# Moving the routing scratch (transposed logits and lane one-hots) to another weight staging slot, with the first-pass weight loads released earlier

A Trainium2 kernel in raw Bass, reviewed for correctness before it was run.

## The reference

~~~python
import numpy as np
import jax
import jax.numpy as jnp
def _softmax(x, axis=-1):
    return jax.nn.softmax(x, axis=axis)
def _gelu(x):
    return jax.nn.gelu(x, approximate=True)
def _silu(x):
    return jax.nn.silu(x)
def _sigmoid(x):
    return jax.nn.sigmoid(x)
def _layernorm(x, axis=-1, eps=1e-05):
    m = jnp.mean(x, axis=axis, keepdims=True)
    v = jnp.var(x, axis=axis, keepdims=True)
    return (x - m) / jnp.sqrt(v + eps)
def _scatter_add(tgt, idx, src, axis=0):
    return tgt.at[idx].add(src)
def _segment_sum(src, seg, n):
    return jax.ops.segment_sum(src, seg, n)
kernel_name = 'mk_prb_d1_jaxref_r8_002e7b'
def setup_inputs(seed: int=0):
    np.random.seed(seed)
    _w = jnp.asarray
    def _L0_attn_setup():
        import jax, jax.numpy as jnp
        import numpy as np
        D_MODEL = 512
        N_Q = 32
        N_KV = 8
        HD = 128
        SLIDE = 64
        def _gqa_swa_attention(q, k, v, slide):
            B, Hq, N, D = q.shape
            Hkv = k.shape[1]
            G = Hq // Hkv
            qg = q.reshape(B, Hkv, G, N, D)
            scale = 1.0 / jnp.sqrt(jnp.asarray(D, q.dtype))
            s = jnp.einsum('bhgnd,bhmd->bhgnm', qg, k) * scale
            i = jnp.arange(N)[:, None]
            j = jnp.arange(N)[None, :]
            mask = j <= i
            if slide > 0:
                mask = mask & (i - j < slide)
            s = jnp.where(mask[None, None, None], s, jnp.asarray(-jnp.inf, s.dtype))
            p = jax.nn.softmax(s, axis=-1)
            o = jnp.einsum('bhgnm,bhmd->bhgnd', p, v)
            return o.reshape(B, Hq, N, D)
        key = jax.random.key(seed)
        ks = jax.random.split(key, 5)
        std = 0.01
        x = jax.random.normal(ks[0], (2, 256, D_MODEL), dtype=jnp.float32)
        wq = jax.random.normal(ks[1], (N_Q * HD, D_MODEL), dtype=jnp.float32) * std
        wk = jax.random.normal(ks[2], (N_KV * HD, D_MODEL), dtype=jnp.float32) * std
        wv = jax.random.normal(ks[3], (N_KV * HD, D_MODEL), dtype=jnp.float32) * std
        wo = jax.random.normal(ks[4], (D_MODEL, N_Q * HD), dtype=jnp.float32) * std
        return {'x': x, 'wq': wq, 'wk': wk, 'wv': wv, 'wo': wo}
    _L0_attn_in = _L0_attn_setup()
    def _L0_ffn_setup():
        import jax, jax.numpy as jnp
        import numpy as np
        TOP_K = 2
        key = jax.random.key(seed)
        k0, k1, k2 = jax.random.split(key, 3)
        B, S, D, H, E = (4, 256, 512, 512, 8)
        sc = 1.0 / np.sqrt(D).astype(np.float32)
        x = jax.random.normal(k0, (B, S, D), dtype=jnp.float32)
        W_gate = jax.random.normal(k1, (D, E), dtype=jnp.float32) * sc
        b_gate = jnp.zeros((E,), dtype=jnp.float32)
        W_e = jax.random.normal(k2, (E, D, H), dtype=jnp.float32) * sc
        b_e = jnp.zeros((E, H), dtype=jnp.float32)
        return {'x': x, 'W_gate': W_gate, 'b_gate': b_gate, 'W_e': W_e, 'b_e': b_e}
    _L0_ffn_in = _L0_ffn_setup()
    _d = {'L0_attn_x': _L0_attn_in['x'], 'L0_attn_wq': _L0_attn_in['wq'], 'L0_attn_wk': _L0_attn_in['wk'], 'L0_attn_wv': _L0_attn_in['wv'], 'L0_attn_wo': _L0_attn_in['wo'], 'L0_ffn_W_gate': _L0_ffn_in['W_gate'], 'L0_ffn_b_gate': _L0_ffn_in['b_gate'], 'L0_ffn_W_e': _L0_ffn_in['W_e'], 'L0_ffn_b_e': _L0_ffn_in['b_e']}
    _x0 = _d['L0_attn_x']
    _d['L0_attn_x'] = jax.random.normal(jax.random.fold_in(jax.random.key(seed), 1), (2, 512, 512), dtype=_x0.dtype)
    del _x0
    return _d
def reference(L0_attn_x, L0_attn_wq, L0_attn_wk, L0_attn_wv, L0_attn_wo, L0_ffn_W_gate, L0_ffn_b_gate, L0_ffn_W_e, L0_ffn_b_e):
    def _L0_attn_ref(x, wq, wk, wv, wo):
        import jax, jax.numpy as jnp
        import numpy as np
        D_MODEL = 512
        N_Q = 32
        N_KV = 8
        HD = 128
        SLIDE = 64
        def _gqa_swa_attention(q, k, v, slide):
            B, Hq, N, D = q.shape
            Hkv = k.shape[1]
            G = Hq // Hkv
            qg = q.reshape(B, Hkv, G, N, D)
            scale = 1.0 / jnp.sqrt(jnp.asarray(D, q.dtype))
            s = jnp.einsum('bhgnd,bhmd->bhgnm', qg, k) * scale
            i = jnp.arange(N)[:, None]
            j = jnp.arange(N)[None, :]
            mask = j <= i
            if slide > 0:
                mask = mask & (i - j < slide)
            s = jnp.where(mask[None, None, None], s, jnp.asarray(-jnp.inf, s.dtype))
            p = jax.nn.softmax(s, axis=-1)
            o = jnp.einsum('bhgnm,bhmd->bhgnd', p, v)
            return o.reshape(B, Hq, N, D)
        B, N, _ = x.shape
        q = (x @ wq.T).reshape(B, N, N_Q, HD).transpose(0, 2, 1, 3)
        k = (x @ wk.T).reshape(B, N, N_KV, HD).transpose(0, 2, 1, 3)
        v = (x @ wv.T).reshape(B, N, N_KV, HD).transpose(0, 2, 1, 3)
        o = _gqa_swa_attention(q, k, v, SLIDE)
        o = o.transpose(0, 2, 1, 3).reshape(B, N, N_Q * HD)
        return o @ wo.T
    def _L0_ffn_ref(x, W_gate, b_gate, W_e, b_e):
        import jax, jax.numpy as jnp
        import numpy as np
        TOP_K = 2
        logits = x @ W_gate + b_gate
        _, top_idx = jax.lax.top_k(logits, TOP_K)
        y_all = jax.nn.relu(jnp.einsum('bsd,edh->bseh', x, W_e) + b_e)
        y = jnp.take_along_axis(y_all, top_idx[..., None], axis=2)
        return y.mean(axis=2)
    x = L0_attn_x
    xn = _layernorm(x, axis=-1)
    x = x + _L0_attn_ref(xn, L0_attn_wq, L0_attn_wk, L0_attn_wv, L0_attn_wo) + _L0_ffn_ref(xn, L0_ffn_W_gate, L0_ffn_b_gate, L0_ffn_W_e, L0_ffn_b_e)
    return x
_drawn_inputs = setup_inputs
def setup_inputs(seed=0):
    import zlib
    import numpy as np
    out = dict(_drawn_inputs(seed))
    spreads = {'L0_ffn_b_gate': (0.0, 0.1), 'L0_ffn_b_e': (0.0, 0.1)}
    factors = {'L0_attn_wq': 8.0, 'L0_attn_wk': 8.0, 'L0_attn_wv': 3.003, 'L0_attn_wo': 2.969}
    for name, (base, spread) in spreads.items():
        noise = np.random.default_rng([zlib.crc32(name.encode()), seed]).standard_normal(out[name].shape)
        drawn = base * np.exp(spread * noise) if base else spread * noise
        out[name] = jnp.asarray(drawn.astype(out[name].dtype))
    for name, factor in factors.items():
        out[name] = (out[name] * factor).astype(out[name].dtype)
    return out
~~~

## The kernel before

This version passed the check below.

Parts that the change does not touch are left out, as marked.

~~~python
import concourse.bass as bass
from concourse import mybir
from contextlib import ExitStack
P = 128
NB, NTOK, DM = 2, 512, 512
ROWS = NB * NTOK
T = ROWS // P
TB = NTOK // P
KC = DM // P
HD = 128
HG = 4
G = 8
E = 8
W = 64
NJ = NTOK // W
KCOLS = W + NTOK
MT = 2 * ROWS // P + E - 1
MP = -(-MT // G)
ML = MT - (G - 1) * MP
NEG = -3.0e38
EPS = 1e-5
ITEM = [("k", 0), ("v", 0), ("t", 0), ("q", 0), ("q", 1), ("q", 2), ("q", 3)]
NI = len(ITEM)
HI_COUNT = [sum(k != "v" for k, _ in ITEM[:i + 1]) for i in range(NI)]
NH = HI_COUNT[-1]
STEPS = T + 2
ITEMS = {0: [(1, 2), (1, 3)], 1: [(1, 4), (1, 5)], 3: [(1, 6)],
         5: [(2, 0), (2, 1)], 6: [(2, 2), (2, 3)], 7: [(2, 4)], 8: [(2, 5), (2, 6)], 9: [(3, 0), (3, 1)]}
ITEM_AHEAD = (0, 1)
OUT_AHEAD = (0, 1)
X_EARLY = (1,)
Y_AHEAD = (2,)
X_STEP = {1: 0, 3: 1, 5: 2}
Y_STEP = {2: 0, 4: 1, 7: 2}
XG_BUF = [0, 1, 0]
CHUNKS = ["e0a", "e0b", "o0", "o1", "e1a", "e1b", "kv", "q0", "q1", "e2a", "e2b"]
SLOT = {"e0a": 0, "e0b": 1, "o0": 2, "o1": 3, "e1a": 0, "e1b": 1, "kv": 2, "q0": 3, "q1": 0, "e2a": 1, "e2b": 2}
FIRST = ["kv", "q0", "q1"]
NC, NF = len(CHUNKS), len(FIRST)
SUM_FIRST = [6, 7]
WARM = 40
FREE = 1
def chunks_of(last):
    return [c for c in CHUNKS if not (last and (c in FIRST or c in ("e2a", "e2b")))]
def tile_at(steps, step, last):
    c = steps.get(step)
    return None if c is None or (last and c >= ML) else c
def split_count(g, name, last=False):
    return NF + g * NC + chunks_of(last).index(name) + 1
def arrived(g, name, last=False):
    slot = SLOT[name]
    ahead = sum(SLOT[c] == slot for c in FIRST)
    a_pass = sum(SLOT[c] == slot for c in CHUNKS)
    order = chunks_of(last)
    return 16 * ahead + g * (16 * a_pass) + 16 * sum(SLOT[c] == slot for c in order[:order.index(name) + 1])
def build(nc, x, wq, wkv, wo, wg, bg, we, be, out):
    fp32, f32r, bf16 = mybir.dt.float32, mybir.dt.float32r, mybir.dt.bfloat16
    u32, i32 = mybir.dt.uint32, mybir.dt.int32
    ALU = mybir.AluOpType
    ACT = mybir.ActivationFunctionType
    AX = mybir.AxisListType
    SCALE = float(HD) ** -0.5
    xn_rows = nc.dram_tensor("xn_rows", (ROWS + P, DM), fp32, kind="Internal").ap()
    y_rows = nc.dram_tensor("y_rows", (ROWS + P, DM), fp32, kind="Internal").ap()
    NZ = 3
    ctx = ExitStack()
    with ctx:
        def sb(name, shape, dt=fp32):
            return ctx.enter_context(nc.sbuf_tensor(name, shape, dt))
        def pair(name, shape):
            return sb(name + "_hi", shape, f32r), sb(name + "_lo", shape, f32r)
        def sem(name):
            return ctx.enter_context(nc.semaphore(name))
        xT = pair("xT", [P, KC, ROWS])
        w_kv = pair("w_kv", [P, 2, KC, P])
        w_q = pair("w_q", [P, HG, KC, P])
        w_o = pair("w_o", [P, HG, DM])
        w_e = pair("w_e", [P, KC, DM])
        stage = sb("stage", [P, 4, 1024])
        kT_both = sb("kT", [P, 2, NB, KCOLS], f32r)
        kT = kT_both[:, 0, :, :], kT_both[:, 1, :, :]
        vT = sb("vT", [P, NTOK])
        v_both = sb("v", [P, NB, 2, TB, 2, HD], f32r)
        v = v_both[:, :, 0, :, :, :], v_both[:, :, 1, :, :, :]
        qT = pair("qT", [P, NB, NJ, HG, W])
        ring = sb("ring", [P, 4, DM])
        pr = ring[:, 0:2, :].rearrange("p b (c n) -> p b c n", c=4)
        xg = ring[:, 2:4, :]
        pT = pair("pT", [P, 2, HG, W])
        oT = pair("oT", [P, HG, P])
        xgT = pair("xgT", [P, KC, P])
        acc = sb("acc", [P, T, DM])
        y = sb("y", [P, DM])
        be_b = sb("be_b", [P, DM])
        ident = sb("ident", [P, P])
        mask = sb("mask", [P, 2, P])
        nmax = sb("nmax", [P, 2, 4])
        rsum = sb("rsum", [P, 2, 4])
        rinv = sb("rinv", [P, 4])
        carry = sb("carry", [P, 3 * MP + 1])
        stats = be_b[:, 192:240].rearrange("p (t n) -> p t n", n=6)
        mv = sb("mv", [P, T, 2])
        ve, sd, rs, tmp = (sb(n, [P, T]) for n in ("ve", "sd", "rs", "tmp"))
        wg_f = be_b[:, 320:352].rearrange("p (k e) -> p k e", e=E)
        bg_b = sb("bg_b", [P, E])
        fold = sb("fold", [P, E])
        below = sb("below", [P, P], bf16)
        ones = sb("ones", [P, P], bf16)
        member = sb("member", [P, T, E], bf16)
        iota_e = sb("iota_e", [P, E])
        iota_t = sb("iota_t", [P, MT])
        steps = sb("steps", [P, 8])
        before = be_b[:, 256:320].rearrange("p (e f) -> p e f", f=E)
        lg = be_b[:, 0:64].rearrange("p (t e) -> p t e", e=E)
        top = be_b[:, 64:128].rearrange("p (t n) -> p t n", n=8)
        topi = be_b[:, 128:192].bitcast(u32).rearrange("p (t n) -> p t n", n=8)
        topf = sb("topf", [P, T, 2])
        tiles_e, tile0, tile1 = (sb(n, [P, E]) for n in ("tiles_e", "tile0", "tile1"))
        expert_f = sb("expert_f", [P, MT])
        expert = sb("expert", [P, MT], i32)
        rank, rtile, rfull, pos, in_tile, off = (sb(n, [P, 2 * T]) for n in
                                                 ("rank", "rtile", "rfull", "pos", "in_tile", "off"))
        base_t = sb("base_t", [P, 2 * T])
        lane = sb("lane", [P, 1])
        lane_rows = sb("lane_rows", [P, 1])
        slot_token = sb("slot_token", [P, MT], u32)
        idx = [sb(f"idx{c}", [P, 1], u32) for c in range(MP)]
        scratch = ring[:, :, :].rearrange("p b n -> p (b n)")
        is_top = scratch[:, 0:128].rearrange("p (a e) -> p a e", e=E)
        prod = scratch[:, 128:256].rearrange("p (a e) -> p a e", e=E)
        cmp_q = scratch[:, 256:368].rearrange("p (a j) -> p a j", j=7)
        cmp_n = scratch[:, 384:448].rearrange("p (e j) -> p e j", j=8)
        prod_e = scratch[:, 448:512].rearrange("p (e f) -> p e f", f=E)
        cmp_t = scratch[:, 512:512 + MT * E].rearrange("p (i e) -> p i e", e=E)
        prod2 = scratch[:, 704:832].rearrange("p (a e) -> p a e", e=E)
        is_tile = scratch[:, 1024:1024 + 2 * T * MT].rearrange("p (a i) -> p a i", i=MT)
        row_parts = scratch[:, 1408:1408 + 2 * T * MT].bitcast(bf16).rearrange("p (a h i) -> p a h i", h=2, i=MT)
        iota_p = be_b[:, 352:352 + P]
        is_lane = stage[:, 1, :].bitcast(bf16).rearrange("p (a n) -> p a n", n=P)
        lgT = stage[:, 1, :]
        y_in = stage[:, :, :].rearrange("p s (t n) -> p (s t) n", n=DM)
        def bank(name):
            return ctx.enter_context(nc.psum_tensor(name, [P, 512], fp32))
        p_item = [bank("p_item0"), bank("p_item1")]
        p_scores = ctx.enter_context(nc.psum_tensor("p_scores", [P, 4, 2, P], fp32))
        p_main, p_small = p_scores[:, :, 0, :], p_scores[:, :, 1, :]
        p_logit = [p_scores[:, 2 * h:2 * h + 2, :, :].rearrange("p a b n -> p (a b n)") for h in range(2)]
        p_pt, p_o, p_out, p_y = bank("p_pt"), bank("p_o"), bank("p_out"), bank("p_y")
        p_ln = [p_pt, p_o, p_y, p_out]
        x_in = [sem(f"x_in{i}") for i in range(T)]
        small_in = sem("small_in")
        w_in = [sem(f"w_in{i}") for i in range(4)]
        w_hi, w_split = sem("w_hi"), sem("w_split")
        be_in = sem("be_in")
        consts, wg_done, pool_chain, dve_chain = sem("consts"), sem("wg_done"), sem("pool_chain"), sem("dve_chain")
        ident_made = sem("ident_made")
        cleared = sem("cleared")
        ln_var, ln_sd, ln_xn = sem("ln_var"), sem("ln_sd"), sem("ln_xn")
        ln_t, ln_hi, ln_lo = sem("ln_t"), sem("ln_hi"), sem("ln_lo")
        xn_kept = [sem(f"xn_kept{i}") for i in range(4)]
        pad_kept = sem("pad_kept")
        lgT_mm, lgT_out, lg_mm, lg_read = sem("lgT_mm"), sem("lgT_out"), sem("lg_mm"), sem("lg_read")
        member_done, rank_mm, routed = sem("member_done"), sem("rank_mm"), sem("routed")
        tiles_done, lanes_done, table_mm, table_done = sem("tiles_done"), sem("lanes_done"), sem("table_mm"), sem("table_done")
        v_shifted = sem("v_shifted")
        item_mm, item_hi, item_out = sem("item_mm"), sem("item_hi"), sem("item_out")
        s_mm, s_masked, s_read, s_max = sem("s_mm"), sem("s_masked"), sem("s_read"), sem("s_max")
        p_exp, p_inv, p_norm = sem("p_exp"), sem("p_inv"), sem("p_norm")
        pt_mm, pt_hi, pt_lo = sem("pt_mm"), sem("pt_hi"), sem("pt_lo")
        o_mm, o_hi, o_lo = sem("o_mm"), sem("o_hi"), sem("o_lo")
        out_mm, out_acc = sem("out_mm"), sem("out_acc")
        idx_done = sem("idx_done")
        xg_in = [sem("xg_in0"), sem("xg_in1")]
        x_mm, x_hi, x_lo = sem("x_mm"), sem("x_hi"), sem("x_lo")
        y_mm, y_bias, y_relu = sem("y_mm"), sem("y_bias"), sem("y_relu")
        y_added = sem("y_added")
        summed, stored = sem("summed"), sem("stored")
        def F(a):
            return a.bitcast(fp32)
        def nth(g, half, i):
            return g * (2 * NI) + half * NI + i
        def items_in(step, last):
            return [(half, i) for half, i in ITEMS.get(step, []) if half == 1 or not last]
        def unit(g, u):
            return FREE + g * T + u
        def tile(g, c):
            return FREE + g * MP + c
        block = ctx.enter_context(nc.Block())
        @block.sync
        def _(sp):
            att = {"kv": lambda g: wkv[g, :, :], "q0": lambda g: wq[g, :, 0:1024], "q1": lambda g: wq[g, :, 1024:2048],
                   "o0": lambda g: wo[g, :, 0:1024], "o1": lambda g: wo[g, :, 1024:2048]}
            for t in range(T):
                sp.dma_start(acc[:, t, :], x[t * P:(t + 1) * P, :]).then_inc(x_in[t], 16)
                if t == TB - 1:
                    sp.dma_start(stage[:, SLOT["kv"], :], att["kv"](0)).then_inc(w_in[SLOT["kv"]], 16)
            sp.dma_start(wg_f[:, :, :], wg.rearrange("(k p) e -> p k e", p=P)).then_inc(small_in, 16)
            sp.dma_start(bg_b[:, :], bg.partition_broadcast(P)).then_inc(small_in, 16)
            for c in FIRST[1:]:
                sp.dma_start(stage[:, SLOT[c], :], att[c](0)).then_inc(w_in[SLOT[c]], 16)
            sp.wait_ge(cleared, 1)
            sp.dma_start(xn_rows[ROWS:ROWS + P, :], y[:, :]).then_inc(pad_kept, 16)
            for t in range(T):
                sp.wait_ge(ln_xn, t + 1)
                sp.dma_start(xn_rows[t * P:(t + 1) * P, :], ring[:, t % 4, :]).then_inc(xn_kept[t % 4], 16)
            def shift_v(g, half):
                b = half % 2
                sp.wait_ge(item_out, nth(g, half, 2) + 1)
                blocks = F(v_both)[:, b, :, :, :, :].rearrange("p h c o d -> p (h c) o d")
                sp.dma_start(blocks[W:P, :, 0, :], blocks[0:W, :, 1, :]).then_inc(v_shifted, 16)
                for h in range(2):
                    c = h * TB
                    sp.dma_start(blocks[0:W, c + 1:c + TB, 0, :], blocks[W:P, c:c + TB - 1, 1, :]).then_inc(v_shifted, 16)
            sp.wait_ge(consts, 1)
            shift_v(0, 0)
            sp.wait_ge(routed, 1)
            sp.wait_ge(table_mm, 1)
            def a_pass(g, last):
                order = chunks_of(last)
                for n, name in enumerate(order):
                    s = SLOT[name]
                    prev = [c for c in order[:n] if SLOT[c] == s]
                    sp.wait_ge(w_split, split_count(g, prev[-1], last) if prev else NF + g * NC)
                    if name[0] == "e":
                        c, half = int(name[1]), "ab".index(name[2])
                        if half == 0:
                            e = sp.value_load(expert[0:1, bass.ds(g * MP + c, 1)], min_val=0, max_val=E - 1)
                        src = we[bass.ds(e, 1), :, half * 1024:(half + 1) * 1024].rearrange("o p n -> (o p) n")
                        sp.dma_start(stage[:, s, :], src).then_inc(w_in[s], 16)
                        if half == 1:
                            sp.wait_ge(y_bias, tile(g, c))
                            sp.dma_start(be_b[:, :], be[bass.ds(e, 1), :].rearrange("o n -> (o n)").partition_broadcast(P)
                                         ).then_inc(be_in, 16)
                    else:
                        sp.dma_start(stage[:, s, :], att[name](g + 1 if name in FIRST else g)).then_inc(w_in[s], 16)
                    if name == "e1a":
                        shift_v(g, 1)
                if not last:
                    shift_v(g, 2)
            with sp.Fori(0, G - 1) as g:
                a_pass(g, False)
            a_pass(G - 1, True)
            sp.wait_ge(y_added, 16 * (NZ + MT))
            sp.wait_ge(w_split, split_count(G - 1, "e1b", True))
            for t in range(T):
                sp.dma_start(y_in[:, t, :], y_rows[t * P:(t + 1) * P, :]).then_inc(x_in[t], 16)
            for t in range(T):
                sp.wait_ge(summed, T if t in SUM_FIRST else len(SUM_FIRST) + t + 1)
                sp.wait_ge(out_acc, unit(G - 1, t + 1))
                sp.dma_start(out[t * P:(t + 1) * P, :], acc[:, t, :]).then_inc(stored, 16)
            sp.wait_ge(stored, 16 * T)
        @block.gpsimd
        def _(pool):
            pool.sem_inc(idx_done, FREE)
            chain = [0]
            def link(ins):
                chain[0] += 1
                ins.then_inc(pool_chain, 1)
                pool.wait_ge(pool_chain, chain[0])
            def select(a, op, fill, base, pattern, mult):
                link(nc.gpsimd.affine_select(out=a, in_=a, compare_op=op, fill=fill, base=base,
                                             pattern=pattern, channel_multiplier=mult))
            def iota(a, pattern, base, mult):
                nc.gpsimd.iota(a, pattern=pattern, base=base, channel_multiplier=mult,
                               allow_small_or_imprecise_dtypes=True)
            link(nc.gpsimd.memset(ident[:, :], 0.0))
            nc.gpsimd.affine_select(out=ident[:, :], in_=ident[:, :], compare_op=ALU.not_equal, fill=1.0, base=0,
                                    pattern=[[-1, P]], channel_multiplier=1).then_inc(ident_made, 1)
            nc.gpsimd.memset(y[:, :], 0.0)
            iota(lane[:, :], [[0, 1]], 0, 1)
            iota(lane_rows[:, :], [[0, 1]], ROWS, 1)
            iota(base_t[:, :], [[P, T], [0, 2]], -ROWS, 0)
            iota(iota_p, [[1, P]], 0, 0)
            link(nc.gpsimd.memset(fold[:, :], 0.0))
            select(fold[:, :], ALU.not_equal, 1.0, 0, [[-1, E]], 1)
            select(fold[:, :], ALU.not_equal, 1.0, -E, [[-1, E]], 1)
            nc.gpsimd.memset(F(xgT[0])[:, :, :], 0.0).then_inc(cleared, 1)
            for b in range(NB):
                nc.gpsimd.memset(F(kT[0])[:, b, 0:W], 0.0)
                nc.gpsimd.memset(F(kT[1])[:, b, 0:W], 0.0)
                nc.gpsimd.memset(F(v_both)[0:W, b, :, 0, 0, :], 0.0)
            iota(iota_e[:, :], [[1, E]], 0, 0)
            iota(iota_t[:, :], [[1, MT]], 0, 0)
            iota(steps[:, :], [[P, 8]], 0, 0)
            link(nc.gpsimd.memset(ones[:, :], 1.0))
            link(nc.gpsimd.memset(below[:, :], 1.0))
            select(below[:, :], ALU.is_gt, 0.0, 0, [[1, P]], -1)
            link(nc.gpsimd.memset(before[:, :, :], 1.0))
            select(before[:, :, :], ALU.is_gt, 0.0, 0, [[1, E], [-1, E]], 0)
            nc.gpsimd.tensor_tensor(carry[:, 0:1], iota_e[:, 0:1], iota_e[:, 0:1], ALU.add).then_inc(consts, 1)
            carried = [0]
            halves = {"kv": [h[:, :, :, :].rearrange("p a k m -> p (a k m)") for h in w_kv]}
            for n in range(2):
                halves[f"q{n}"] = [h[:, 2 * n:2 * n + 2, :, :].rearrange("p a k m -> p (a k m)") for h in w_q]
                halves[f"o{n}"] = [h[:, 2 * n:2 * n + 2, :].rearrange("p k m -> p (k m)") for h in w_o]
                for c in range(MP):
                    halves[f"e{c}{'ab'[n]}"] = [h[:, 2 * n:2 * n + 2, :].rearrange("p k m -> p (k m)") for h in w_e]
            def lo(name, count):
                pool.wait_ge(w_hi, count)
                hi_ap, lo_ap = halves[name]
                nc.gpsimd.tensor_tensor(lo_ap, stage[:, SLOT[name], :], F(hi_ap), ALU.subtract).then_inc(w_split, 1)
            def held():
                carried[0] = carried[0] % (3 * MP) + 1
                n = carried[0]
                nc.gpsimd.tensor_tensor(carry[:, n:n + 1], iota_e[:, 0:1], iota_e[:, 0:1], ALU.add)
            lo("kv", 1)
            pool.wait_ge(cleared, 1)
            pool.wait_ge(small_in, 32)
            link(nc.gpsimd.tensor_copy(xgT[0][:, :, 0:E], wg_f[:, :, :]))
            nc.gpsimd.tensor_tensor(xgT[0][:, :, E:2 * E], wg_f[:, :, :], F(xgT[0])[:, :, 0:E],
                                    ALU.subtract).then_inc(wg_done, 1)
            link(nc.gpsimd.memset(mask[:, :, :], 0.0))
            for half in range(2):
                m = mask[half * W:(half + 1) * W, :, :]
                select(m, ALU.is_gt, NEG, 0, [[0, 2], [1, P]], -1)
                select(m, ALU.is_ge, NEG, W, [[0, 2], [-1, P]], 1)
            link(nc.gpsimd.memset(mask[:, 0, 0:W], NEG))
            lo("q0", 2)
            lo("q1", 3)
            y_parts = y_rows.rearrange("(z n p) d -> z p n d", z=NZ, p=P)
            for z in range(NZ):
                nc.gpsimd.dma_start(y_parts[z, :, :, :], y[:, :].unsqueeze(1).to_broadcast([P, (ROWS + P) // P // NZ, DM])
                                    ).then_inc(y_added, 16)
            pool.wait_ge(tiles_done, 1)
            for n, part in enumerate((base_t, off)):
                nc.gpsimd.tensor_tensor(row_parts[:, :, n, :], is_tile, part[:, :].unsqueeze(2).to_broadcast([P, 2 * T, MT]),
                                        ALU.mult).then_inc(lanes_done, 1)
            pool.wait_ge(y_added, 16 * NZ)
            pool.wait_ge(table_done, 1)
            pool.wait_ge(pad_kept, 16)
            for s in range(4):
                pool.wait_ge(xn_kept[s], 16 * (T // 4))
            def gather(g, c):
                pool.wait_ge(y_added, 16 * (NZ - MP + 1) + g * (16 * MP) + 16 * c)
                pool.wait_ge(x_mm, tile(g, 0) if c < 2 else tile(g, 1))
                held()
                nc.gpsimd.tensor_copy(idx[c][:, :], slot_token[:, bass.ds(g * MP + c, 1)]).then_inc(idx_done, 1)
                pool.wait_ge(idx_done, tile(g, c) + 1)
                held()
                nc.gpsimd.indirect_dma_start(xg[:, XG_BUF[c], :], None, xn_rows,
                                             bass.IndirectOffsetOnAxis(ap=idx[c][:, 0:1], axis=0)
                                             ).then_inc(xg_in[XG_BUF[c]], 16)
            def add(g, c):
                pool.wait_ge(y_relu, tile(g, c) + 1)
                pool.wait_ge(y_added, 16 * NZ + g * (16 * MP) + 16 * c)
                held()
                nc.gpsimd.indirect_dma_start(y_rows, bass.IndirectOffsetOnAxis(ap=idx[c][:, 0:1], axis=0),
                                             y[:, :], None, compute_op=ALU.add).then_inc(y_added, 16)
            def a_pass(g, last):
                gather(g, 0)
                gather(g, 1)
                for name in ("e0a", "e0b", "o0", "o1"):
                    lo(name, split_count(g, name, last))
                add(g, 0)
                for name in ("e1a", "e1b"):
                    lo(name, split_count(g, name, last))
                if not last:
                    gather(g, 2)
                if not last:
                    for name in FIRST:
                        lo(name, split_count(g, name))
                add(g, 1)
                if not last:
                    for name in ("e2a", "e2b"):
                        lo(name, split_count(g, name, last))
                    add(g, 2)
            with pool.Fori(0, G - 1) as g:
                a_pass(g, False)
            a_pass(G - 1, True)
            for t in SUM_FIRST + [t for t in range(T) if t not in SUM_FIRST]:
                pool.wait_ge(x_in[t], 32)
                pool.wait_ge(out_acc, unit(G - 2, t + 1) if t in SUM_FIRST else unit(G - 1, t + 1))
                nc.gpsimd.tensor_tensor(acc[:, t, :], acc[:, t, :], y_in[:, t, :], ALU.add).then_inc(summed, 1)
        @block.scalar
        def _(act):
            for signal in (p_exp, pt_hi, o_hi, x_hi, y_relu):
                act.sem_inc(signal, FREE)
            hi_of = {"kv": w_kv[0][:, :, :, :].rearrange("p a k m -> p (a k m)")}
            for n in range(2):
                hi_of[f"q{n}"] = w_q[0][:, 2 * n:2 * n + 2, :, :].rearrange("p a k m -> p (a k m)")
                hi_of[f"o{n}"] = w_o[0][:, 2 * n:2 * n + 2, :].rearrange("p k m -> p (k m)")
                for c in range(MP):
                    hi_of[f"e{c}{'ab'[n]}"] = w_e[0][:, 2 * n:2 * n + 2, :].rearrange("p k m -> p (k m)")
            def hi(name, count):
                act.wait_ge(w_in[SLOT[name]], count)
                nc.scalar.copy(hi_of[name], stage[:, SLOT[name], :]).then_inc(w_hi, 1)
            def item(g, half, i):
                kind, n = ITEM[i]
                if kind == "v":
                    return
                b = half % 2
                act.wait_ge(item_mm, nth(g, half, i) + 1)
                src = p_item[(half * NI + i) % 2]
                if kind == "k":
                    nc.scalar.copy(kT[0][:, b, W:KCOLS], src[:, :]).then_inc(item_hi, 1)
                elif kind == "q":
                    nc.scalar.copy(qT[0][:, b, :, n, :],
                                   src[:, :].rearrange("p (j q) -> p j q", j=NJ)).then_inc(item_hi, 1)
                else:
                    nc.scalar.copy(v[0][:, b, :, 1, :],
                                   src[:, :].rearrange("p (j d) -> p j d", j=4)).then_inc(item_hi, 1)
            def root(half):
                act.wait_ge(ln_var, half + 1)
                at = slice(half * TB, (half + 1) * TB)
                nc.scalar.activation(sd[:, at], ve[:, at], ACT.Sqrt).then_inc(ln_sd, 1)
            def x_hi_half(t):
                act.wait_ge(ln_t, t + 1)
                nc.scalar.copy(xT[0][:, :, t * P:(t + 1) * P],
                               p_ln[t % 4][:, :].rearrange("p (k c) -> p k c", k=KC)).then_inc(ln_hi, 1)
            root(0)
            hi("kv", 16)
            for t in range(TB):
                x_hi_half(t)
            hi("q0", 16)
            hi("q1", 16)
            root(1)
            item(0, 0, 0)
            x_hi_half(4)
            x_hi_half(5)
            item(0, 0, 2)
            item(0, 0, 3)
            x_hi_half(6)
            x_hi_half(7)
            def logits_out(h):
                act.wait_ge(lgT_mm, h + 1)
                nc.scalar.copy(lgT[:, h * 512:(h + 1) * 512], p_logit[h]).then_inc(lgT_out, 1)
            logits_out(0)
            logits_out(1)
            for i in range(4, NI):
                item(0, 0, i)
            item(0, 1, 0)
            item(0, 1, 1)
            def rows_hi(g, s, last):
                if tile_at(X_STEP, s, last) is not None:
                    act.wait_ge(x_mm, tile(g, X_STEP[s]) + 1)
                    nc.scalar.copy(xgT[0][:, :, :].rearrange("p k c -> p (k c)"), p_y[:, :]).then_inc(x_hi, 1)
            def a_pass(g, last):
                for s in range(STEPS):
                    mine = items_in(s, last)
                    ahead = int(s in OUT_AHEAD)
                    for half, i in mine[:ahead]:
                        item(g, half, i)
                    if 1 <= s <= T:
                        act.wait_ge(pt_mm, unit(g, s))
                        nc.scalar.copy(pT[0][:, :, :, :].rearrange("p j h q -> p (j h q)"),
                                       p_pt[:, :]).then_inc(pt_hi, 1)
                    if s in X_EARLY:
                        rows_hi(g, s, last)
                    if s == 0:
                        act.wait_ge(y_mm, tile(g, 0))
                        for name in ("e0a", "e0b"):
                            hi(name, arrived(g, name, last))
                    if s == 1:
                        act.wait_ge(out_mm, unit(g, 0))
                        for name in ("o0", "o1"):
                            hi(name, arrived(g, name, last))
                    if s < T:
                        act.wait_ge(s_max, unit(g, s + 1))
                        for c in range(4):
                            e = nc.scalar.activation(pr[:, s % 2, c, :], pr[:, s % 2, c, :], ACT.Exp,
                                                     bias=nmax[:, s % 2, c:c + 1], scale=1.0,
                                                     accum_out=rsum[:, s % 2, c:c + 1])
                        e.then_inc(p_exp, 1)
                    for half, i in mine[ahead:]:
                        item(g, half, i)
                    if s == 4 and not last:
                        for name in FIRST[1:]:
                            hi(name, arrived(g, name))
                    if s not in X_EARLY:
                        rows_hi(g, s, last)
                    if tile_at(Y_STEP, s, last) is not None:
                        c = Y_STEP[s]
                        act.wait_ge(y_bias, tile(g, c) + 1)
                        act.wait_ge(y_added, 16 * NZ + g * (16 * MP) + 16 * c)
                        nc.scalar.activation(y[:, :], p_y[:, :], ACT.Relu, scale=0.5).then_inc(y_relu, 1)
                    if 1 <= s <= T:
                        act.wait_ge(o_mm, unit(g, s))
                        nc.scalar.copy(oT[0][:, :, :].rearrange("p h (j q) -> p j h q", j=2),
                                       p_o[:, :].rearrange("p (j h q) -> p j h q", j=2, h=HG)).then_inc(o_hi, 1)
                    if s in (2, 4) and tile_at(Y_STEP, {2: 4, 4: 7}[s], last) is not None:
                        act.wait_ge(y_mm, tile(g, s // 2))
                        for name in (f"e{s // 2}a", f"e{s // 2}b"):
                            hi(name, arrived(g, name, last))
                    if s == 3 and not last:
                        act.wait_ge(item_mm, nth(g, 2, 0))
                        hi("kv", arrived(g, "kv"))
            with act.Fori(0, G - 1) as g:
                a_pass(g, False)
            a_pass(G - 1, True)
        @block.vector
        def _(dve):
            for signal in (s_masked, s_read, s_max, p_inv, p_norm, pt_lo, o_lo, out_acc, x_lo, y_bias):
                dve.sem_inc(signal, FREE)
            chain = [0]
            def link(ins):
                chain[0] += 1
                ins.then_inc(dve_chain, 1)
                dve.wait_ge(dve_chain, chain[0])
            def item(g, half, i):
                kind, n = ITEM[i]
                b = half % 2
                src = p_item[(half * NI + i) % 2]
                if kind == "v":
                    dve.wait_ge(item_mm, nth(g, half, i) + 1)
                    nc.vector.tensor_copy(vT[:, :], src[:, :]).then_inc(item_out, 1)
                    return
                dve.wait_ge(item_hi, g * (2 * NH) + half * NH + HI_COUNT[i])
                if kind == "k":
                    nc.vector.tensor_tensor(kT[1][:, b, W:KCOLS], src[:, :], F(kT[0])[:, b, W:KCOLS],
                                            ALU.subtract).then_inc(item_out, 1)
                elif kind == "q":
                    nc.vector.tensor_tensor(qT[1][:, b, :, n, :], src[:, :].rearrange("p (j q) -> p j q", j=NJ),
                                            F(qT[0])[:, b, :, n, :], ALU.subtract).then_inc(item_out, 1)
                else:
                    nc.vector.tensor_tensor(v[1][:, b, :, 1, :], src[:, :].rearrange("p (j d) -> p j d", j=4),
                                            F(v[0])[:, b, :, 1, :], ALU.subtract).then_inc(item_out, 1)
            def statistics(half):
                at = slice(half * TB, (half + 1) * TB)
                for t in range(half * TB, (half + 1) * TB):
                    dve.wait_ge(x_in[t], 16)
                    nc.vector.bn_stats(stats[:, t, :], acc[:, t, :]).then_inc(dve_chain, 1)
                    chain[0] += 1
                dve.wait_ge(dve_chain, chain[0])
                for t in range(half * TB, (half + 1) * TB):
                    ins = nc.vector.bn_aggr(mv[:, t, :], stats[:, t, :])
                link(ins)
                nc.vector.tensor_scalar(ve[:, at], mv[:, at, 1], EPS, None, ALU.add).then_inc(ln_var, 1)
# ... lines 528 to 611 left out
            item(0, 0, 6)
            nc.vector.tensor_tensor(is_lane, row(iota_p, n_tk, P), over(pos[:, :], n_tk, P), ALU.is_equal).then_inc(lanes_done, 1)
            item(0, 1, 0)
            item(0, 1, 1)
            dve.wait_ge(table_mm, 1)
            part = p_out[:, P:P + 2 * MT]
            link(nc.vector.tensor_scalar(expert_f[:, :], part[:, 0:MT], lane_rows[:, 0:1], None, ALU.add))
# ... lines 619 to 694 left out
        def _(pe):
# ... lines 696 to 706 left out
            A = slice(None)
            def item(g, half, i, last=False):
# ... lines 709 to 711 left out
                if i == 0 and half in (0, 2):
                    pe.wait_ge(w_split, 1 if half == 0 else split_count(g, "kv"))
                if i == 3 and half in (0, 2):
                    pe.wait_ge(w_split, 2 if half == 0 else split_count(g, "q0"))
                if i == 5 and half in (0, 2):
                    pe.wait_ge(w_split, NF if half == 0 else split_count(g, "q1"))
                if half != 0 or i >= 2:
                    pe.wait_ge(item_out, nth(g, half, i if kind == "t" else i - 1))
# ... lines 720 to 761 left out
            for t in range(T):
                pe.wait_ge(lgT_out, t // TB + 1)
                ins = nc.tensor.matmul(p_y[:, t * E:(t + 1) * E], lgT[:, t * P:(t + 1) * P], fold[:, :],
                                       start=True, stop=True)
            ins.then_inc(lg_mm, 1)
# ... lines 767 to 784 left out
            for a in range(2 * T):
                ins = nc.tensor.matmul(p_out[:, P:P + 2 * MT], is_lane[:, a, :],
                                       row_parts[:, a, :, :].rearrange("p h i -> p (h i)"),
                                       start=(a == 0), stop=(a == 2 * T - 1), skip_group_check=True)
            ins.then_inc(table_mm, 1)
            def expert(g, s, last):
                if tile_at(Y_STEP, s, last) is not None:
                    c = Y_STEP[s]
                    pe.wait_ge(w_split, split_count(g, f"e{c}b", last))
                    pe.wait_ge(x_lo, tile(g, c) + 1)
                    product(p_y[:, :], [(cut(xgT, A, k, A), cut(w_e, A, k, A)) for k in range(KC)]).then_inc(y_mm, 1)
            def a_pass(g, last):
                for s in range(STEPS):
# ... lines 798 to 842 left out
                    if s >= 2:
                        u = s - 2
                        if u == 0:
                            pe.wait_ge(w_split, split_count(g, "o1", last))
                        pe.wait_ge(out_acc, unit(g, u))
                        pe.wait_ge(o_hi, unit(g, u + 1))
# ... lines 849 to 871 left out
def kernel(**inputs):
# ... lines 873 to 892 left out
    args = [nc.dram_tensor(f"in_{n}", v.shape, mybir.dt.from_np(v.dtype), kind="ExternalInput").ap()
            for n, v in a.items()]
    args.append(nc.dram_tensor("out_0", (ROWS, DM), mybir.dt.float32, kind="ExternalOutput").ap())
# ... lines 896 to 899 left out
~~~

## The change

The transposed logits `lgT` and the one-hot matrix `is_lane` move from staging slot 1 to the slot of `o1`, which holds `q0` during the prologue and is refilled last in the first pass. The sync engine then waits for the routing-table matmuls only before it loads `o1`, so the first expert's weights can stream in as soon as `routed` says the expert numbers are known. ScalarE waits for `q0` to be split before it writes the logits over that slot.

~~~diff
--- before.py
+++ after.py
@@ -135,10 +135,10 @@
         prod2 = scratch[:, 704:832].rearrange("p (a e) -> p a e", e=E)
         is_tile = scratch[:, 1024:1024 + 2 * T * MT].rearrange("p (a i) -> p a i", i=MT)
         row_parts = scratch[:, 1408:1408 + 2 * T * MT].bitcast(bf16).rearrange("p (a h i) -> p a h i", h=2, i=MT)
         iota_p = be_b[:, 352:352 + P]
-        is_lane = stage[:, 1, :].bitcast(bf16).rearrange("p (a n) -> p a n", n=P)
-        lgT = stage[:, 1, :]
+        is_lane = stage[:, SLOT["o1"], :].bitcast(bf16).rearrange("p (a n) -> p a n", n=P)
+        lgT = stage[:, SLOT["o1"], :]
         y_in = stage[:, :, :].rearrange("p s (t n) -> p (s t) n", n=DM)
         def bank(name):
             return ctx.enter_context(nc.psum_tensor(name, [P, 512], fp32))
         p_item = [bank("p_item0"), bank("p_item1")]
@@ -213,15 +213,16 @@
                     sp.dma_start(blocks[0:W, c + 1:c + TB, 0, :], blocks[W:P, c:c + TB - 1, 1, :]).then_inc(v_shifted, 16)
             sp.wait_ge(consts, 1)
             shift_v(0, 0)
             sp.wait_ge(routed, 1)
-            sp.wait_ge(table_mm, 1)
             def a_pass(g, last):
                 order = chunks_of(last)
                 for n, name in enumerate(order):
                     s = SLOT[name]
                     prev = [c for c in order[:n] if SLOT[c] == s]
                     sp.wait_ge(w_split, split_count(g, prev[-1], last) if prev else NF + g * NC)
+                    if name == "o1":
+                        sp.wait_ge(table_mm, 1)
                     if name[0] == "e":
                         c, half = int(name[1]), "ab".index(name[2])
                         if half == 0:
                             e = sp.value_load(expert[0:1, bass.ds(g * MP + c, 1)], min_val=0, max_val=E - 1)
@@ -423,8 +424,9 @@
             x_hi_half(7)
             def logits_out(h):
                 act.wait_ge(lgT_mm, h + 1)
                 nc.scalar.copy(lgT[:, h * 512:(h + 1) * 512], p_logit[h]).then_inc(lgT_out, 1)
+            act.wait_ge(w_split, 2)
             logits_out(0)
             logits_out(1)
             for i in range(4, NI):
                 item(0, 0, i)
~~~

## The check

The check is the build for the chip, then a run in the instruction-level simulator with its race detector on. The run must end, and the outputs must be finite and agree with the reference within bounds. The ways it can end:

A. it passes
B. a data race: two accesses to the same memory (SBUF, PSUM or DRAM) that nothing orders, a PSUM bank conflict among them
C. a semaphore race: a wait that different increments can meet, or an increment or clear that is not ordered with a wait and can change what the wait sees
D. deadlock or hang: instructions wait on each other for ever, whether the build finds the cycle, the simulator stops, or the run times out
E. NaN or inf turns up in an output or on the way
F. wrong values: finite, but they differ from the reference by more than the check allows
G. a read of memory that was never written or still holds another tile's data, or an access out of bounds
H. the build refuses the kernel: no space, an operand or instruction that the hardware rules do not allow, or a check of the builder such as low-precision accumulation
I. the chip stops the program with an error

## The review, before the run

**New tenant of slot 3.**
- `lgT` and `is_lane` now sit in `stage[:, 3, :]`, filled in the prologue by the `q0` DMA.
- The readers of `q0` are ScalarE's `hi("q0", 16)` and GpSimd's `lo("q0", 2)`. The latter waits for `w_hi` to reach 2 and then raises `w_split` to 2.
- The added `act.wait_ge(w_split, 2)` therefore orders the first `lgT` write after both reads. Only GpSimd increments `w_split`, in the order kv, q0, q1, so the count is unambiguous.
- DVE writes `is_lane` later in the chain: `lgT_out`, PE's logit matmuls, `lg_mm`, DVE. The move does not alter that chain. Safe.

**Leaving slot 3.** `o1` has no earlier chunk in slot 3 within a pass. It waits for `w_split >= NF + g*NC` and now also for `table_mm >= 1`, which follows PE's last read of `is_lane`. In later trips the second wait is already met. Safe.

**Deadlock.**
- GpSimd reaches `lo("q0")` after `cleared`, `small_in` and `w_hi >= 2`. ScalarE issues `hi("q0")` before the new wait, so no cycle forms.
- `table_mm` needs `lanes_done` from DVE and GpSimd. None of the shown work on that path needs `o1`. Safe.

**Early loads into slots 0, 1 and 2.**
- `e0a` waits for `w_split >= 3`, so `q1` is consumed. `e0b` enters slot 1, which the scratch no longer uses. `o0` enters slot 2 after kv is split.
- The `arrived` counts are unchanged: `CHUNKS`, `FIRST` and `SLOT` are the same. `value_load(expert…)` still follows `routed`.

**What else the removed wait protected.** This deserves the least trust. The old `sp.wait_ge(table_mm, 1)` stood before every DMA of the first pass, not only those into `stage`. After `e0b`, `a_pass` also issues `sp.dma_start(be_b[:, :], be[bass.ds(e, 1), :]…)`, which writes all 512 columns of `be_b`.

`be_b` is itself prologue scratch. `stats`, `wg_f`, `before`, `lg`, `top` and `topi` are views of it. So is `iota_p = be_b[:, 352:352 + P]`, columns 352 to 479. The first group should be dead once the experts are computed. `iota_p` is not: DVE reads it in `nc.vector.tensor_tensor(is_lane, row(iota_p, n_tk, P), …).then_inc(lanes_done, 1)`, after `item(0, 0, 6)`.

With g = 0 and c = 0, the waits ahead of that DMA are:
- `y_bias >= tile(0, 0) = FREE = 1`, which `dve.sem_inc(signal, FREE)` meets at the start of the DVE program;
- `w_split >= 3`, which only says that the prologue weights are split;
- `item_out >= 3`, from `shift_v(0, 0)`;
- `routed >= 1`.

`routed` is incremented in lines not shown. It guards `expert`, which comes from `expert_f`, and `expert_f` is reused as a temporary right after DVE's `table_mm` wait. The increment thus almost certainly precedes `item(0, 0, 6)` and the `is_lane` instruction. Starting weights between `routed` and `table_mm` also only makes sense if `routed` comes first.

So nothing orders the bias DMA's write after DVE's read of `iota_p`. Formerly the path was `is_lane`, `lanes_done`, PE's table matmuls, `table_mm`, SP. Now the `table_mm` wait comes one chunk group too late, at `o1`, after `e0a`, `e0b`, the bias row and `o0`. If the DMA won, bias values would replace lane numbers and the token table would be wrong. The race detector should report the unordered pair first.

The repair is a wait for `table_mm`, or for DVE's lane comparison, before the first `be_b` load. Moving `iota_p` out of `be_b` would also do.

**Numerics and shapes.** Slot 3 has the same size and bitcast as slot 1. No arithmetic changes.

A: 13%, B: 76%, C: 2%, D: 2%, E: 1%, F: 4%, G: 1%, H: 1%, I: 0%

Forecast: B

## The result

The version failed with a data race.

~~~text
RaceCondition: Single-core race (core 0)
WRITE(be_b) without proper synchronization with prior op READ(be_b) which is DVE instruction #90, but this WRITE is only synchronized with DVE instructions through #85. The current op is SDMA packets on HWDGE queue of SP (qSPDynamicHW) engines 0,1,2,3,4,5,6,7,8,9,10,11,12,13,14,15 (#27 on engine 0).
Prior Instruction I-1197 : DVE TensorTensor out=[dt.bfloat16@stage_set+6144:[[8192, 128], [1, 2048]]] in=[dt.float32@be_b_set+352:[[512, 128], [0, 16], [1, 128]], dt.float32@pos_set:[[16, 128], [1, 16], [0, 128]]] op=AluOpType.is_equal  update:S[lanes_done]++1
Current Instruction I-132 :  SP DMACopy out=[dt.float32@be_b_set:[[512, 128], [1, 512]], R64[SP_bcreg0_lo:SP_bcreg0_hi]] in=[dt.float32@in_be_set:R[SP_tmp_130][[0, 128], [1, 512]], R64[SP_bcreg0_lo:SP_bcreg0_hi]] queue=qSPDynamicHW mode=Copy oob_is_err=True cce_op=AluOpType.bypass single_packet=False ant_dge_precooked=True  update:S[be_in]+=16
~~~

## The repair

A later version passed the same check. Against the failing version:

~~~diff
--- before.py
+++ after.py
@@ -224,18 +224,19 @@
                         sp.wait_ge(table_mm, 1)
                     if name[0] == "e":
                         c, half = int(name[1]), "ab".index(name[2])
                         if half == 0:
                             e = sp.value_load(expert[0:1, bass.ds(g * MP + c, 1)], min_val=0, max_val=E - 1)
                         src = we[bass.ds(e, 1), :, half * 1024:(half + 1) * 1024].rearrange("o p n -> (o p) n")
                         sp.dma_start(stage[:, s, :], src).then_inc(w_in[s], 16)
                         if half == 1:
                             sp.wait_ge(y_bias, tile(g, c))
+                            sp.wait_ge(table_mm, 1)
                             sp.dma_start(be_b[:, :], be[bass.ds(e, 1), :].rearrange("o n -> (o n)").partition_broadcast(P)
                                          ).then_inc(be_in, 16)
                     else:
                         sp.dma_start(stage[:, s, :], att[name](g + 1 if name in FIRST else g)).then_inc(w_in[s], 16)
                     if name == "e1a":
                         shift_v(g, 1)
                 if not last:
                     shift_v(g, 2)
             with sp.Fori(0, G - 1) as g:
~~~

## Why

**The fault.** `be_b` has two uses. In the passes it holds one expert's bias row. In the prologue it is scratch, and one of its views is `iota_p = be_b[:, 352:352 + P]`, columns 352 to 479. DVE reads that view when it builds the lane one-hots: `nc.vector.tensor_tensor(is_lane, row(iota_p, n_tk, P), over(pos[:, :], n_tk, P), ALU.is_equal).then_inc(lanes_done, 1)`.

Before the change, `sp.wait_ge(table_mm, 1)` stood ahead of `a_pass`, so it covered every DMA of the first pass. `table_mm` is raised by the last table matmul, and those matmuls read `is_lane`. The wait therefore also proved that DVE had finished with `iota_p`.

The change moves the wait under `if name == "o1":`. `CHUNKS` begins `e0a, e0b, o0, o1`, and the bias DMA into `be_b` is issued with `e0b`, two chunks ahead of the wait. The wait still guards the slot that `is_lane` moved to. It no longer guards `be_b`.

**What is left in front of the first bias DMA.**
- `sp.wait_ge(y_bias, tile(g, c))` asks for `tile(0, 0) = FREE = 1`. The `dve.sem_inc(signal, FREE)` loop at the head of the DVE program already gives 1. This wait protects one bias row from the next and says nothing of the prologue.
- `w_split >= NF = 3` says that the prologue weights are split.
- `item_out >= 3`, `consts`, `routed` and the earlier SP waits order only earlier work.

**The message.** The prior read is an `is_equal` `TensorTensor`. Its input is `be_b_set+352` with 128 columns repeated 16 times, which is `iota_p` for 2T = 16 assignments. Its output starts at bf16 element 6144 of `stage_set`, which is 3 × 2048, so slot 3. It updates `lanes_done`. The current operation is a DMA from `in_be_set` over all 512 columns of `be_b`. The read is DVE instruction #90, and the write is ordered only through #85.

The DMA is "#27 on engine 0". By the code, 25 SP DMAs precede the first pass: eight of `x`, one of kv, two small ones, two of q, one pad, eight of `xn_rows`, three from `shift_v`. Then come `e0a`, `e0b` and the bias row, which is number 27 counted from zero. That fits g = 0, c = 0, although the message does not say how it numbers.

**The repair.** The one added line, `sp.wait_ge(table_mm, 1)` directly before the bias DMA, puts the order back: the `is_lane` instruction, the table matmuls that read its result, `table_mm`, SP, the write to `be_b`. This is a real cure, since the write cannot be issued until the read's consumer has finished.

The first expert's weight loads `e0a` and `e0b` are still released before `table_mm`. In later trips the wait is already met. The wait kept at `o1` is now redundant, because SP always issues the `e0b` bias DMA before `o1`; it is neither part of the fault nor of the cure. The move to `SLOT["o1"]` and ScalarE's `act.wait_ge(w_split, 2)` are untouched by the repair.

**Not settled.** The run stopped at the first race, so it does not show whether a wrong value would have resulted. Which wait gives the bound of #85 depends on DVE lines that are left out. A narrower cure, a wait on `lanes_done` (which GpSimd raises too, so the wait must ask for the full count), or an `iota_p` outside `be_b`, was not run.

## On a chip

It could do harm: the code leaves nothing between the bias DMA and DVE's read of `iota_p`, and the Trainium skill's architecture page says that engines run in parallel and meet only through semaphores. If the bias row landed first, the lane comparison would use bias values and the token table would be wrong with no error. Whether the timing on a chip would let the DMA win is not shown.

## The review in hindsight

The forecast was right and named the exact pair. The deciding step was to ask "What else the removed wait protected" instead of stopping once slot 3 was shown safe. The review followed `be_b` to its prologue views, found `iota_p` still live, and evaluated the remaining guard with numbers: `tile(0, 0) = FREE = 1`, met at the start of the DVE program.

It placed the `routed` increment before the `is_lane` instruction by inference, as the line is left out, and said so; the bound of #85 against #90 agrees with that placing. Its list of waits ahead of the DMA is not complete, since it omits `consts`, `cleared` and `ln_xn`. None of these orders the read, so the conclusion stands.

The repair it offered first, "a wait for `table_mm` … before the first `be_b` load", is the one that later passed.

## What to carry to other kernels

When a wait is moved later or narrowed to one buffer, list every read and write that used to follow it and find what each now relies on. A wait placed for one buffer can also protect others that merely came after it in the same queue, such as scratch views carved out of a buffer that gets its real tenant later. A semaphore given a free first count, as `y_bias` is by `FREE`, gives no protection at a wait that the free count alone meets, here the first bias row of the first trip.
